# A change to a kernel

A Trainium2 kernel in Tile. Each change is traced through the code before it is run; then its result is given, and at the end why.

## The inputs

From the reference program:

~~~python
kernel_name = 'mk_prb_d2_jaxref_r4_e6f30c'
~~~

The reference program's inputs, by name, type and shape:

~~~text
L0_attn_x: float32 [8, 512, 256]
L0_attn_Wq: float32 [256, 1024]
L0_attn_bq: float32 [1024]
L0_attn_Wk: float32 [256, 1024]
L0_attn_bk: float32 [1024]
L0_attn_Wv: float32 [256, 1024]
L0_attn_bv: float32 [1024]
L0_attn_Wo: float32 [1024, 256]
L0_attn_bo: float32 [256]
L0_ffn_weight_int8: int8 [256, 256]
L0_ffn_weight_scale: float32 [256, 1]
L0_ffn_bias: float32 [256]
L1_attn_compare_left: float32 [256, 64]
L1_attn_compare_right: float32 [256, 64]
L1_attn_threshold: float32 [1]
L1_attn_gate_bias: float32 [1]
L1_ffn_W_r: float32 [256, 256]
L1_ffn_W_k: float32 [256, 256]
L1_ffn_W_v: float32 [256, 256]
L1_ffn_mu_r: float32 [256]
L1_ffn_mu_k: float32 [256]
~~~

## The kernel

This version passes the check below.

~~~python
from contextlib import ExitStack
import concourse.bass as bass
import concourse.tile as tile
from concourse import mybir
from concourse.masks import make_causal_mask, make_identity
from concourse._compat import with_exitstack
F32 = mybir.dt.float32
BF16 = mybir.dt.bfloat16
I8 = mybir.dt.int8
AF = mybir.ActivationFunctionType
ALU = mybir.AluOpType
AX = mybir.AxisListType
PSUM = bass.MemoryType.PSUM
P = 128
B, S, D = 8, 512, 256
H, L = 16, 64
NT = S // P
NK = D // P
NG = H // 4
NP = H // 2
KC = 64
WARM = 13
LN_EPS = 1e-5
Q_EPS = 1e-5
MASKED = -8e9
BIG = 3.0e38
Q = 32
NH = NP // 4
UNITS = ((15,), (14, 0), (13, 1), (12, 2), (11, 3), (10, 4), (9, 5), (8, 6), (7,))
RUNS = (UNITS[0:2], UNITS[2:4], UNITS[4:6], UNITS[6:8], UNITS[8:9])
PLACE = {i: n for n, i in enumerate(i for us in UNITS for i in us)}
BIAS = 2 * S
TURNS = BIAS + 3 * NP
ROUND = 12582912.0
@with_exitstack
def two_layers(
    ctx: ExitStack, tc, x, turns, Wq, Wk, Wv, Wo, w8, rows, sides, second, gates, out,
):
    nc = tc.nc
    const = ctx.enter_context(tc.tile_pool(name="const", bufs=1))
    big = ctx.enter_context(tc.tile_pool(name="big", bufs=2))
    small = ctx.enter_context(tc.tile_pool(name="small", bufs=8))
    xpool = ctx.enter_context(tc.tile_pool(name="xpool", bufs=1))
    far = ctx.enter_context(tc.tile_pool(name="far", bufs=1, space=bass.MemoryType.DRAM))
    ps = ctx.enter_context(tc.tile_pool(name="ps", bufs=8, space=PSUM))
    def bank(name):
        return ps.tile([P, S], F32, tag="b", name=name)
    def whole(name, columns=S):
        t = big.tile([P, NK * (S + 1)], F32, tag="big", name=name)
        return t[:, : NK * columns].rearrange("p (k n) -> p k n", k=NK)
    def tokens(b):
        return x[b].rearrange("(t p) c -> p t c", p=P)
    def output_tile(name):
        return xpool.tile([P, NT, D], F32, tag="x1", name=name, bufs=3)
    x1_far = [far.tile([P, NT * D], F32, name=f"x1f_{b}") for b in range(B - 1)]
    xn_far = [far.tile([P, NK * S], F32, name=f"xnf_{b}") for b in range(B)]
    def load_x(b, parts=1):
        t = xpool.tile([P, NT, D], F32, tag="x", name=f"x_{b}")
        for h in range(parts):
            rows = slice(h * NT // parts, (h + 1) * NT // parts)
            nc.sync.dma_start(t[:, rows, :], tokens(b)[:, rows, :])
        return t
    cs = const.tile([P, TURNS], F32, name="cs")
    wqkv = [const.tile([P, NG, NK, 4 * L], F32, name=f"w{n}") for n in "qkv"]
    def load_group(which, g, n=1):
        nc.sync.dma_start(wqkv[which][:, g : g + n], (Wq, Wk, Wv)[which][:, g : g + n])
    x_next = [load_x(0, 2)]
    load_group(0, 0)
    load_group(1, 0)
    nc.sync.dma_start(cs, turns)
    load_group(0, 1)
    load_group(1, 1)
    load_group(2, 0, 2)
    ident = const.tile([P, P], F32, name="ident")
    make_identity(nc, ident)
    warm = bank("warm")
    for _ in range(WARM):
        nc.tensor.matmul(warm[:, :P], ident, ident, start=True, stop=True)
    cmask = const.tile([P, S], F32, name="cmask")
    nc.gpsimd.memset(cmask, 0.0)
    for j in range(4):
        own = cmask[j * Q : j * Q + Q, S - Q :]
        nc.gpsimd.affine_select(
            out=own, in_=own, compare_op=ALU.is_ge, fill=MASKED, base=0,
            pattern=[[-1, Q]], channel_multiplier=1,
        )
    mhalf = const.tile([P, NT], F32, name="mhalf")
    nc.gpsimd.memset(mhalf, -0.5)
    crl = const.tile([P, NK, 2 * KC], F32, name="crl")
    w2 = wqkv[1].rearrange("p g k n -> p (g k n)")[:, : 3 * NK * D].rearrange(
        "p (j k n) -> p j k n", j=3, k=NK
    )
    gs = const.tile([P, 2 * NK + 2], F32, name="gs")
    nmus = const.tile([P, 2 * NK], F32, name="nmus")
    tg = gs[:, 2 * NK :]
    w8b = const.tile([P, NK, D], BF16, name="w8b")
    rw = const.tile([P, 3, D], F32, name="rw")
    bob = rw[:, 1, :]
    xs = const.tile([P, 2], F32, name="xs")
    def load_second():
        nc.scalar.dma_start(crl, sides.rearrange("(k p) n -> p k n", p=P))
        nc.scalar.dma_start(gs, gates)
    def spread_second():
        nc.vector.tensor_scalar(crl[:, :, :KC], crl[:, :, :KC], 1.0 / D**0.5, None, ALU.mult)
        nc.vector.tensor_scalar(nmus, gs[:, : 2 * NK], -1.0, 1.0, ALU.mult, ALU.add)
    def statistics(src, name, parts=1):
        st = small.tile([P, NT, 6], F32, tag="st", name=f"st_{name}", bufs=2)
        mv = small.tile([P, NT, 2], F32, tag="mv", name=f"mv_{name}", bufs=2)
        ve = small.tile([P, NT], F32, tag="ve", name=f"ve_{name}", bufs=2)
        rstd = small.tile([P, NT], F32, tag="rstd", name=f"rstd_{name}", bufs=2)
        for h in range(parts):
            rows = slice(h * NT // parts, (h + 1) * NT // parts)
            for t in range(NT)[rows]:
                nc.vector.bn_stats(st[:, t, :], src[:, t, :])
            for t in range(NT)[rows]:
                nc.vector.bn_aggr(mv[:, t, :], st[:, t, :])
            nc.vector.tensor_scalar(ve[:, rows], mv[:, rows, 1], LN_EPS, None, ALU.add)
            nc.gpsimd.tensor_tensor(rstd[:, rows], ve[:, rows], mhalf[:, rows], ALU.pow)
        return mv, rstd
    def normalise(src, dst, stats):
        mv, rstd = stats
        for t in range(NT):
            nc.vector.tensor_scalar(
                dst[:, t, :], src[:, t, :], mv[:, t, 0:1], rstd[:, t : t + 1],
                ALU.subtract, ALU.mult,
            )
    x1s = {}
    def fetch_output(b, dst):
        x1s[b] = dst
        nc.sync.dma_start(dst.rearrange("p t n -> p (t n)"), x1_far[b])
    def fetch_input(b, r):
        nc.sync.dma_start(r.rearrange("p a n -> p (a n)"), xn_far[b])
        return r
    def quantise(b, r, xq):
        r = r.rearrange("p a n -> p (a n)")
        xq_ = xq.rearrange("p k n -> p (k n)")
        nc.gpsimd.tensor_scalar(r, r, xs[:, 1:2], ROUND, ALU.mult, ALU.add)
        nc.gpsimd.tensor_scalar(xq_, r, -ROUND, -128.0, ALU.add, ALU.max)
        nc.gpsimd.tensor_scalar(xq_, xq_, 127.0, 127.0, ALU.min, ALU.min)
    def clip(r, xq):
        r = r.rearrange("p a n -> p (a n)")
        xq_ = xq.rearrange("p k n -> p (k n)")
        nc.vector.tensor_scalar(xq_, r, -ROUND, -128.0, ALU.add, ALU.max)
        nc.vector.tensor_scalar(xq_, xq_, 127.0, 127.0, ALU.min, ALU.min)
    def add_quantised(b, half, xq, u):
        rows = slice(2 * half, 2 * half + 2)
        acc = bank(f"acc_{b}_{half}").rearrange("p (j n) -> p j n", j=2)
        for j in range(2):
            tok = bass.ts(2 * half + j, P)
            for k in range(NK):
                nc.tensor.matmul(
                    acc[:, j, :], xq[:, k, tok], w8b[:, k, :], start=(k == 0), stop=(k == NK - 1)
                )
        u = u.rearrange("p (j n) -> p j n", j=2)
        for j in range(2):
            nc.vector.scalar_tensor_tensor(
                u[:, j, :], acc[:, j, :], xs[:, 0:1], rw[:, 0, :], ALU.mult, ALU.mult
            )
        nc.gpsimd.tensor_tensor(x1s[b][:, rows, :], x1s[b][:, rows, :], u, ALU.add)
    xns, xts, mixed, lr, pcs, sums = {}, {}, {}, {}, {}, {}
    def norm(b, dst):
        xns[b] = dst
        stats = statistics(x1s[b], f"b{b}")
        return lambda: normalise(x1s[b], dst, stats)
    def turn_input(b, dst):
        nc.vector.memset(dst[:, :, 0:1], 0.0)
        for k in range(NK):
            pb = bank(f"pyt_{b}_{k}")
            for t in range(NT):
                nc.tensor.transpose(
                    pb[:, bass.ts(t, P)], xns[b][:, t, bass.ts(k, P)], ident
                )
            nc.scalar.copy(dst[:, k, 1:], pb)
        xts[b] = dst
    def sides_of(b, one, two):
        pb = bank(f"plr_{b}")
        for k in range(NK):
            nc.tensor.matmul(
                pb, crl[:, k, :], xts[b][:, k, 1:], start=(k == 0), stop=(k == NK - 1)
            )
        nc.scalar.copy(one, pb)
        nc.sync.dma_start(two[:KC, :], one[KC:, :])
        nc.sync.dma_start(two[KC:, :], one[:KC, :])
        lr[b] = one, two
    first_sides = wqkv[0].rearrange("p g k n -> p (g k n)")[:, : 2 * S].rearrange(
        "p (t s) -> p t s", t=2
    )
    with ExitStack() as c0:
        c0.enter_context(tc.manual_schedule())
        def pool(name, bufs, **kw):
            return c0.enter_context(tc.tile_pool(name=name, bufs=bufs, **kw))
        work = pool("work", 1)
        qk = pool("qk", 4)
        prob = pool("prob", 4)
        attp = pool("att", 4)
        away = pool("away", 2, space=bass.MemoryType.DRAM)
        def line(name):
            return work.tile([P, S], F32, tag="w", name=name, bufs=2)
        wo = work.tile([P, NP, D], F32, name="wo")
        rest = {}
        def load_rest():
            rest[0] = work.tile([P, NK, D // 4], mybir.dt.int32, tag="xq", name="w8i")
            for dst, src in (
                (wo, Wo.rearrange("(c p) n -> p c n", p=P)),
                (rest[0], w8.rearrange("(k p) n -> p k n", p=P)),
                (rw, rows.to_broadcast([P, 3 * D]).rearrange("p (r n) -> p r n", r=3)),
            ):
                nc.scalar.dma_start(dst, src)
        def spread_rest():
            nc.vector.tensor_copy(w8b, rest.pop(0).bitcast(I8))
            nc.gpsimd.tensor_tensor(bob, bob, rw[:, 2, :], ALU.add)
        xnT = {}
        amax = work.tile([P, B], F32, name="amax")
        normed, seen = {}, {}
        def look_at(b):
            xt = x_next.pop(0)
            seen[b] = xt, statistics(xt, f"a{b}", parts=2 if b == 0 else 1)
        def prepare(b):
            xt, stats = seen.pop(b)
            normalise(xt, xt, stats)
            normed[b] = xt
            nc.vector.tensor_reduce(
                amax[:, b : b + 1], xt, AX.XY, ALU.max, apply_absolute_value=True
            )
        def transpose_x(b):
            xn = normed.pop(b)
            xnT[b] = whole(f"xnT_{b}")
            for k in range(NK):
                pb = bank(f"pxt_{b}_{k}")
                for t in range(NT):
                    nc.tensor.transpose(
                        pb[:, bass.ts(t, P)], xn[:, t, bass.ts(k, P)], ident
                    )
                nc.scalar.copy(xnT[b][:, k, :], pb)
            nc.sync.dma_start(xn_far[b], xnT[b].rearrange("p k n -> p (k n)"))
        spread = {}
        def greatest():
            m = small.tile([P, 1], F32, tag="m", name="m", bufs=1)
            nc.vector.tensor_reduce(m, amax, AX.X, ALU.max)
            spread[0] = line("mm")[:, :P]
            nc.vector.tensor_copy(spread[0], m.to_broadcast([P, P]))
        def scale_of_x():
            pb = bank("pmax")
            nc.tensor.transpose(pb[:, :P], spread.pop(0), ident)
            g = small.tile([P, 1], F32, tag="g", name="g", bufs=1)
            nc.vector.tensor_reduce(g, pb[:, :P], AX.X, ALU.max)
            nc.vector.tensor_scalar(xs[:, 0:1], g, 1.0 / 127.0, Q_EPS, ALU.mult, ALU.max)
            nc.vector.reciprocal(xs[:, 1:2], xs[:, 0:1])
        atts = {}
        def fetch(b):
            x1s[b] = output_tile(f"x1_{b}")
            nc.sync.dma_start(x1s[b], tokens(b))
        def add_biases(b):
            for t in range(NT):
                nc.gpsimd.tensor_tensor(x1s[b][:, t, :], x1s[b][:, t, :], bob, ALU.add)
        products = {}
        def output_product(at, half):
            pw = bank(f"pw_{at}_{half}").rearrange("p (j n) -> p j n", j=2)
            for j in range(2):
                tok = bass.ts(2 * half + j, P)
                for p in range(4):
                    nc.tensor.matmul(
                        pw[:, j, :], atts[at, p][:, tok], wo[:, 4 * (at % NH) + p, :],
                        start=(p == 0), stop=(p == 3),
                    )
            products[at, half] = pw
        def add_output(at, half):
            b, g = divmod(at, NH)
            rows = slice(2 * half, 2 * half + 2)
            nc.vector.tensor_tensor(
                x1s[b][:, rows, :], products.pop((at, half)), x1s[b][:, rows, :], ALU.add
            )
            if g == NH - 1 and half == 1 and b < B - 1:
                nc.sync.dma_start(x1_far[b], x1s[b].rearrange("p t n -> p (t n)"))
        def finish(at):
            for half in range(2):
                output_product(at, half)
                add_output(at, half)
        heads_of, vs = {}, {}
        evicted, stores = {}, {}
        def project_qk(at, which):
            b, g = divmod(at, NG)
            w = wqkv[which]
            l, y = (
                work.tile([P, 2, S], F32, tag=tag, name=f"{tag}_{at}_{which}", bufs=2) for tag in "ly"
            )
            for t in range(2):
                pb = bank(f"pq_{at}_{which}_{t}")
                for k in range(NK):
                    nc.tensor.matmul(
                        pb, w[:, g, k, bass.ts(t, P)], xnT[b][:, k, :],
                        start=(k == 0), stop=(k == NK - 1),
                    )
                bias = BIAS + which * NP + 2 * g + t
                nc.scalar.activation(l[:, t, :], pb, AF.Identity, bias=cs[:, bias : bias + 1])
            for n in range(4):
                nc.sync.dma_start(y[bass.ts(n ^ 1, Q)], l[bass.ts(n, Q)])
            evicted[at, which] = l, y
        def turn_qk(at, which):
            l, y = evicted.pop((at, which))
            h = qk.tile([P, 2, S], F32, tag=f"h{which}", name=f"h_{at}_{which}")
            for dst, src, table in ((h, l, cs[:, :S]), (y, y, cs[:, S : 2 * S])):
                nc.vector.tensor_tensor(
                    dst, src, table[:, None, :].to_broadcast([P, 2, S]), ALU.mult
                )
            nc.gpsimd.tensor_tensor(h, h, y, ALU.add)
            heads_of[at, which] = h
        def project_v(at):
            b, g = divmod(at, NH)
            stores[at] = away.tile([4, P, NT * P], F32, tag="v", name=f"va_{at}")
            for half in range(2):
                v = work.tile([P, 4, 2, P], F32, tag="v", name=f"v_{at}_{half}", bufs=2)
                for j in range(2):
                    pb = bank(f"pv_{at}_{half}_{j}")
                    for k in range(NK):
                        nc.tensor.matmul(
                            pb.rearrange("p (g n) -> p g n", g=2),
                            xnT[b][:, k, bass.ts(2 * half + j, P)],
                            wqkv[2][:, 2 * g : 2 * g + 2, k, :],
                            start=(k == 0), stop=(k == NK - 1),
                        )
                    nc.scalar.copy(v[:, :, j, :], pb.rearrange("p (r n) -> p r n", r=4))
                nc.sync.dma_start(
                    stores[at][:, :, half * 2 * P : half * 2 * P + 2 * P].rearrange("r p n -> p r n"),
                    v.rearrange("p r t n -> p r (t n)"),
                )
        def load_v(at):
            there = stores.pop(at)
            vs[at] = work.tile([P, 4, NT, P], F32, tag="vr", name=f"vr_{at}")
            for j in range(4):
                nc.sync.dma_start(
                    vs[at][j * Q : j * Q + Q].rearrange("p c t n -> p c (t n)"),
                    there[j].rearrange("(c k) n -> k c n", c=4),
                )
        scored, chances, turned, sums_of, weighed = {}, {}, {}, {}, {}
        def scores(at, run):
            for us in RUNS[run]:
                banks = [bank(f"sc_{at}_{us[0]}_{e}") for e in range(2)]
                col = 0
                for i in us:
                    n = Q * (i + 1)
                    scored[at, i] = [b[:, col : col + n] for b in banks]
                    for j in range(4):
                        q, k = (heads_of[2 * at + j // 2, which] for which in range(2))
                        for e in range(2):
                            rows = slice(e * L, e * L + L)
                            nc.tensor.matmul(
                                scored[at, i][e][j * Q : j * Q + Q, :],
                                q[rows, j % 2, bass.ts(i, Q)], k[rows, j % 2, :n],
                                start=True, stop=True,
                            )
                    col += n
        def soften(at, run):
            if at not in sums_of:
                sums_of[at] = [
                    small.tile([P, 2 * len(PLACE)], F32, tag=f"{n}16", name=f"{n}_{at}", bufs=2)
                    for n in ("nm", "sm", "rs")
                ]
            nm, sm, _ = sums_of[at]
            for us in RUNS[run]:
                if (at, run) == (last, 0):
                    p = qk.tile([P, 2, S], F32, tag="h0", name=f"p_{at}_{us[0]}")
                else:
                    p = prob.tile([P, 2, S], F32, tag="p", name=f"p_{at}_{us[0]}")
                col = 0
                for i in us:
                    n = Q * (i + 1)
                    chances[at, i] = p[:, :, col : col + n]
                    for e, sc in enumerate(scored.pop((at, i))):
                        c = 2 * PLACE[i] + e
                        nc.vector.tensor_tensor_reduce(
                            p[:, e, col : col + n], sc, cmask[:, S - n :], -1.0 / L**0.5, BIG,
                            ALU.add, ALU.min, nm[:, c : c + 1],
                        )
                        nc.scalar.activation(
                            p[:, e, col : col + n], p[:, e, col : col + n], AF.Exp,
                            bias=nm[:, c : c + 1], scale=-1.0, accum_out=sm[:, c : c + 1],
                        )
                    col += n
        def divide(at, run):
            _, sm, rs = sums_of[at]
            for us in RUNS[run]:
                first = 2 * PLACE[us[0]]
                which = slice(first, first + 2 * len(us))
                nc.vector.reciprocal(rs[:, which], sm[:, which])
                for i in us:
                    for e in range(2):
                        c = 2 * PLACE[i] + e
                        p = chances[at, i][:, e, :]
                        nc.gpsimd.tensor_scalar(p, p, rs[:, c : c + 1], 1.0, ALU.mult, ALU.mult)
        def pitch(c):
            return NT * 4 - 4 * c - 1
        def turn(at, run):
            if at not in turned:
                turned[at] = [
                    prob.tile([P, 2, 4 * pitch(c) + 1, Q], F32, tag=f"t{c}", name=f"t_{at}_{c}", bufs=1)
                    for c in range(NT)
                ]
            for i in (i for us in RUNS[run] for i in us):
                p = chances.pop((at, i))
                for c in range(i // 4 + 1):
                    n = min(4, i + 1 - 4 * c)
                    at_ = i - 4 * c
                    nc.vector.transpose(
                        turned[at][c][:, :, at_ : at_ + (n - 1) * pitch(c) + 1 : pitch(c), :],
                        p[:, :, c * P : c * P + n * Q].rearrange("p e (c n) -> p e c n", n=Q),
                    )
        def weigh(at):
            t = turned.pop(at)
            banks = [bank(f"av_{at}_{j}") for j in range(4)]
            for i in range(S // Q):
                c, m = divmod(i, 4)
                for j in range(4):
                    rows = slice(j * Q, j * Q + Q)
                    for e in range(2):
                        nc.tensor.matmul(
                            banks[j][e * L : e * L + L, i * Q :],
                            vs[at][rows, m, c, bass.ts(e, L)],
                            t[c][rows, e, m * pitch(c) + m : m * pitch(c) + NT * 4 - 4 * c, :],
                            start=(i == 0), stop=(i == S // Q - 1),
                        )
            weighed[at] = banks
        def keep_weighed(at):
            g = at % NH
            for j, av in enumerate(weighed.pop(at)):
                atts[at, j] = attp.tile([P, S], F32, tag="att", name=f"att_{at}_{j}")
                bv = BIAS + 2 * NP + 4 * g + j
                nc.scalar.activation(atts[at, j], av, AF.Identity, bias=cs[:, bv : bv + 1])
        cuts = {}
        def cut(pool_, shape, tag, n, length=NT * D):
            t = pool_.tile(shape, F32, tag=tag, name=f"cut_{tag}", bufs=1)
            axes = " ".join("abcd"[: len(shape) - 1])
            t = t.rearrange(f"p {axes} -> p ({axes})")
            cuts[tag] = [t[:, k * length : (k + 1) * length] for k in range(n)]
        def by_tokens(t):
            return t.rearrange("p (t n) -> p t n", t=NT)
        late = {}
        def fetch_late(b):
            if b < B - 1:
                tag, k = {2: ("vr", 0), 3: ("vr", 1), 4: ("t1", 0), 5: ("t1", 1), 6: ("t2", 0)}[b]
                fetch_output(b, by_tokens(cuts[tag][k]))
            if b > 2:
                late[b] = fetch_input(b, cuts["wo"][b % 2].rearrange("p (k n) -> p k n", k=NK))
        def round_late(b):
            r = late[b].rearrange("p a n -> p (a n)")
            nc.gpsimd.tensor_scalar(r, r, xs[:, 1:2], ROUND, ALU.mult, ALU.add)
        def clip_late(b):
            xq = work.tile([P, NK, S], BF16, tag="xq", name=f"xq_{b}")
            clip(late.pop(b), xq)
            return xq
        def complete(b, xq):
            for half in range(2):
                add_quantised(b, half, xq, line(f"u_{b}_{half}"))
        def mix_before(b, s):
            mx = work.tile([P, NK, S], F32, tag="yl"[s], name=f"mix_{b}_{s}", bufs=2)
            for k in range(NK):
                nc.scalar.activation(
                    mx[:, k, :], xts[b][:, k, :S], AF.Copy,
                    scale=nmus[:, s * NK + k : s * NK + k + 1],
                )
            mixed[b, s] = mx
        def mix_own(b, s):
            mx = mixed[b, s]
            for k in range(NK):
                nc.vector.scalar_tensor_tensor(
                    mx[:, k, :], xts[b][:, k, 1:], gs[:, s * NK + k : s * NK + k + 1], mx[:, k, :],
                    ALU.mult, ALU.add,
                )
        def compare(b):
            one, two = lr.pop(b)
            es = [qk.tile([P, 2, S], F32, tag="h0", name=f"e_{b}_{n}") for n in range(2)]
            nm = small.tile([P, NT], F32, tag="nm4", name=f"nm4_{b}", bufs=2)
            nb = small.tile([P, NT], F32, tag="nb4", name=f"nb4_{b}", bufs=2)
            sm = small.tile([P, NT], F32, tag="sm4", name=f"sm4_{b}", bufs=2)
            rs = small.tile([P, NT], F32, tag="rs4", name=f"rs4_{b}", bufs=2)
            cs_ = [bank(f"c_{b}_{i}") for i in range(NT)]
            for i in range(NT):
                left, right = (one, two) if i % 2 == 0 else (two, one)
                rows = slice(i % 2 * KC, i % 2 * KC + KC)
                nc.tensor.matmul(
                    cs_[i], left[rows, bass.ts(i, P)], right[rows, :], start=True, stop=True
                )
            for i, c in enumerate(cs_):
                nc.vector.tensor_reduce(nm[:, i : i + 1], c, AX.X, ALU.max, negate=True)
                if i % 2:
                    two_ = slice(i - 1, i + 1)
                    nc.vector.tensor_scalar(
                        nb[:, two_], nm[:, two_], tg[:, 1:2], tg[:, 1:2], ALU.subtract, ALU.add
                    )
            for i, c in enumerate(cs_):
                e = es[i // 2][:, i % 2, :]
                nc.scalar.activation(
                    e, c, AF.Exp, bias=nb[:, i : i + 1], accum_out=sm[:, i : i + 1]
                )
                nc.vector.scalar_tensor_tensor(
                    e, c, tg[:, 0:1], e, ALU.is_gt, ALU.mult
                )
            nc.vector.reciprocal(rs, sm)
            pcs[b], sums[b] = es, rs
        def key(b):
            xk = mixed.pop((b, 1))
            kk = prob.tile([P, NK, S], F32, tag="p", name=f"kk_{b}")
            for m in range(NK):
                pb = bank(f"pk_{b}_{m}")
                for k in range(NK):
                    nc.tensor.matmul(
                        pb, w2[:, 1, k, bass.ts(m, P)], xk[:, k, :],
                        start=(k == 0), stop=(k == NK - 1),
                    )
                nc.scalar.activation(kk[:, m, :], pb, AF.Relu)
                nc.gpsimd.tensor_tensor(kk[:, m, :], kk[:, m, :], kk[:, m, :], ALU.mult)
            return kk
        def gate(b):
            xr = mixed.pop((b, 0))
            r = prob.tile([P, NT, D], F32, tag="p", name=f"gate_{b}")
            for half in range(2):
                pb = bank(f"pg_{b}_{half}").rearrange("p (j n) -> p j n", j=2)
                for j in range(2):
                    for k in range(NK):
                        nc.tensor.matmul(
                            pb[:, j, :], xr[:, k, bass.ts(2 * half + j, P)], w2[:, 0, k, :],
                            start=(k == 0), stop=(k == NK - 1),
                        )
                nc.scalar.activation(r[:, 2 * half : 2 * half + 2, :], pb, AF.Sigmoid)
            return r
        def value(b, half, r, kk):
            rows = slice(2 * half, 2 * half + 2)
            pb = bank(f"pvv_{b}_{half}").rearrange("p (j n) -> p j n", j=2)
            for j in range(2):
                for k in range(NK):
                    nc.tensor.matmul(
                        pb[:, j, :], kk[:, k, bass.ts(2 * half + j, P)], w2[:, 2, k, :],
                        start=(k == 0), stop=(k == NK - 1),
                    )
            nc.vector.tensor_tensor(r[:, rows, :], pb, r[:, rows, :], ALU.mult)
            nc.gpsimd.tensor_tensor(r[:, rows, :], r[:, rows, :], x1s[b][:, rows, :], ALU.add)
        def turn_chances(b):
            es = pcs.pop(b)
            pt = [qk.tile([P, 2, NT, P], F32, tag="h1", name=f"ptc_{b}_{n}") for n in range(2)]
            for i in range(NT):
                tr = bank(f"trc_{b}_{i}").rearrange("p (m n) -> p m n", m=NT)
                for m in range(NT):
                    nc.tensor.transpose(tr[:, m, :], es[i // 2][:, i % 2, bass.ts(m, P)], ident)
                if i % 2 == 0:
                    nc.scalar.copy(pt[i // 2][:, i % 2], tr)
                else:
                    nc.vector.tensor_copy(pt[i // 2][:, i % 2], tr)
            return pt
        def end(b, ats, pt, r, y):
            rs, xn = sums[b], xns[b]
            for at in ats:
                po = bank(f"po_{b}_{at}").rearrange("p (j n) -> p j n", j=2)
                for j in range(2):
                    for m in range(NT):
                        nc.tensor.matmul(
                            po[:, j, :], pt[at // 2][:, j, m, :], xn[:, m, :],
                            start=(m == 0), stop=(m == NT - 1),
                        )
                for j in range(2):
                    i = at + j
                    nc.vector.scalar_tensor_tensor(
                        y[:, i, :], po[:, j, :], rs[:, i : i + 1], r[:, i, :],
                        ALU.mult, ALU.add,
                    )
                    if b == B - 1:
                        nc.sync.dma_start(out[b].rearrange("(t p) c -> p t c", p=P)[:, i, :], y[:, i, :])
                if b < B - 1:
                    nc.sync.dma_start(
                        out[b].rearrange("(t p) c -> p t c", p=P)[:, at : at + 2, :], y[:, at : at + 2, :]
                    )
        last = B * NH - 1
        def project(at, which):
            for half in range(2):
                project_qk(2 * at + half, which)
        look_at(0)
        prepare(0)
        transpose_x(0)
        project_qk(0, 0)
        project_qk(0, 1)
        turn_qk(0, 0)
        project_qk(1, 0)
        turn_qk(0, 1)
        x_next.append(load_x(1))
        project_qk(1, 1)
        for which in (1, 0, 2):
            load_group(which, 2, 2)
        turn_qk(1, 0)
        project_v(0)
        turn_qk(1, 1)
        look_at(1)
        prepare(1)
        project_qk(2, 1)
        project_qk(2, 0)
        scores(0, 0)
        soften(0, 0)
        turn_qk(2, 1)
        divide(0, 0)
        project_qk(3, 1)
        load_v(0)
        load_rest()
        load_second()
        turn_qk(2, 0)
        project_qk(3, 0)
        scores(0, 1)
        soften(0, 1)
        turn(0, 0)
        divide(0, 1)
        for at in range(last):
            b, g = divmod(at, NH)
            two = at + 2 <= last
            if at >= 1:
                if g == 0 and b < B - 1:
                    fetch(b)
                if at in (last - 3, last - 2):
                    s_ = at - last + 3
                    fetch_output(s_, output_tile(f"x1e_{s_}"))
                    xnl = fetch_input(s_, work.tile([P, NK, S], F32, tag="xnl", name=f"xnl_{s_}"))
                scores(at, 0)
                turn(at - 1, 4)
                soften(at, 0)
                if at == last - 3:
                    scale_of_x()
                weigh(at - 1)
                keep_weighed(at - 1)
                turn_qk(2 * at + 2, 1)
                load_v(at)
                divide(at, 0)
                turn_qk(2 * at + 3, 1)
                if at == last - 2:
                    first_norm = norm(0, xpool.tile([P, NT, D], F32, tag="x", name="yn_0"))
                scores(at, 1)
                soften(at, 1)
                turn(at, 0)
            if g == 1 and b + 2 < B:
                look_at(b + 2)
            if at >= 1:
                divide(at, 1)
                project(at + 1, 0)
            elif at == 0:
                project_v(1)
            if at in (last - 3, last - 2):
                xq = work.tile([P, NK, S], BF16, tag="xq", name=f"xq_{s_}")
                quantise(s_, xnl, xq)
            if at == 0:
                turn_qk(3, 1)
            scores(at, 2)
            soften(at, 2)
            if at >= 1:
                turn_qk(2 * at + 2, 0)
            turn(at, 1)
            divide(at, 2)
            if g == 1 and b + 2 < B:
                prepare(b + 2)
            if at == last - 1:
                turn_qk(2 * at + 3, 0)
            if at >= 1:
                project_v(at + 1)
            else:
                transpose_x(1)
                x_next.append(load_x(2))
            if at == last - 1:
                break
            scores(at, 3)
            soften(at, 3)
            turn_qk(2 * at + 3, 0)
            turn(at, 2)
            divide(at, 3)
            if g == 0 and 1 <= b < B - 1:
                transpose_x(b + 1)
                if b + 2 < B:
                    x_next.append(load_x(b + 2))
            if at in (last - 3, last - 2):
                for half in range(2):
                    add_quantised(s_, half, xq, line(f"u_{s_}_{half}"))
            if 1 <= at < last - 1:
                finish(at - 1)
            if at == last - 2:
                first_norm()
            scores(at, 4)
            soften(at, 4)
            turn(at, 3)
            if two:
                project(at + 2, 1)
            divide(at, 4)
            if at == 0:
                spread_rest()
                spread_second()
                fetch(0)
            if g == 0 and b < B - 1:
                add_biases(b)
            if at == last - 4:
                greatest()
        at = last
        scores(at - 1, 3)
        soften(at - 1, 3)
        nc.sync.dma_start(w2, second.rearrange("j (k p) n -> p j k n", p=P))
        turn(at - 1, 2)
        divide(at - 1, 3)
        scores(at - 1, 4)
        soften(at - 1, 4)
        output_product(at - 2, 0)
        scores(at, 0)
        soften(at, 0)
        add_output(at - 2, 0)
        divide(at - 1, 4)
        output_product(at - 2, 1)
        turn_input(0, whole("yt_0", S + 1))
        for s in (1, 0):
            mix_before(0, s)
        turn(at - 1, 3)
        turn(at - 1, 4)
        add_output(at - 2, 1)
        fetch(B - 1)
        late[2] = fetch_input(2, work.tile([P, NK, S], F32, tag="xnl", name="xnl_2"))
        divide(at, 0)
        scores(at, 1)
        soften(at, 1)
        weigh(at - 1)
        for s in (1, 0):
            mix_own(0, s)
        stats_1 = statistics(x1s[1], "b1")
        divide(at, 1)
        keep_weighed(at - 1)
        load_v(at)
        add_biases(B - 1)
        turn(at, 0)
        scores(at, 2)
        soften(at, 2)
        sides_of(0, first_sides[:, 0, :], first_sides[:, 1, :])
        turn(at, 1)
        divide(at, 2)
        scores(at, 3)
        soften(at, 3)
        for half in range(2):
            output_product(at - 1, half)
        turn(at, 2)
        divide(at, 3)
        for half in range(2):
            add_output(at - 1, half)
        scores(at, 4)
        soften(at, 4)
        turn(at, 3)
        divide(at, 4)
        kk = key(0)
        turn(at, 4)
        r = gate(0)
        round_late(2)
        weigh(at)
        xq = clip_late(2)
        keep_weighed(at)
        cut(work, [P, 4, NT, P], "vr", 2)
        fetch_late(2)
        cut(prob, [P, 2, 4 * pitch(0) + 1, Q], "t0", 3)
        xns[1] = by_tokens(cuts["t0"][1])
        normalise(x1s[1], xns[1], stats_1)
        for half in range(2):
            value(0, half, r, kk)
        compare(0)
        finish(at)
        for b in range(B):
            if b == 0:
                cut(prob, [P, 2, 4 * pitch(1) + 1, Q], "t1", 2)
                cut(prob, [P, 2, 4 * pitch(2) + 1, Q], "t2", 1)
                cut(work, [P, NP, D], "wo", 2)
            if b + 3 < B:
                fetch_late(b + 3)
            if b > 0:
                compare(b)
                kk = key(b)
            if b + 1 < B:
                turn_input(b + 1, whole(f"yt_{b + 1}", S + 1))
            if b > 0 and b + 2 < B:
                xq = clip_late(b + 2)
            if b == 0:
                pt = turn_chances(b)
            elif b + 1 < B:
                mix_before(b + 1, 1)
                mix_own(b + 1, 1)
            if b > 0:
                r = gate(b)
            if b + 1 < B:
                sides_of(
                    b + 1, *(attp.tile([P, S], F32, tag="att", name=f"lr_{b + 1}_{n}") for n in range(2))
                )
            if b == 0:
                mix_before(1, 1)
                mix_own(1, 1)
            if b + 1 < B:
                mix_before(b + 1, 0)
            if b > 0:
                for half in range(2):
                    value(b, half, r, kk)
            if b + 3 < B:
                round_late(b + 3)
            if b > 0:
                pt = turn_chances(b)
            if b + 2 < B:
                complete(b + 2, xq)
            if b + 1 < B:
                mix_own(b + 1, 0)
            y = work.tile([P, NT, D], F32, tag="v", name=f"y_{b}", bufs=2)
            end(b, (0,), pt, r, y)
            if b + 2 < B:
                normal = norm(b + 2, by_tokens(cuts["t0"][(b + 2) % 3]))
            end(b, (2,), pt, r, y)
            if b + 2 < B:
                normal()
def _layouts(i):
    import numpy as np
    def groups(a):
        return np.asarray(a).reshape(NK, P, NG, 4 * L).transpose(1, 2, 0, 3)
    def heads(a, n):
        return np.asarray(a).reshape(n, H, L // 2, 2).transpose(0, 1, 3, 2).reshape(n, H * L)
    def cols(a):
        return np.asarray(a).reshape(-1, P).T
    def side(names, axis):
        return np.concatenate([np.asarray(i[n]) for n in names], axis=axis)
    angle = np.arange(S, dtype=np.float32)[None, :] * (
        np.float32(1.0)
        / np.float32(10000.0) ** (np.float32(2.0) * np.arange(L // 2, dtype=np.float32) / np.float32(L))
    )[:, None]
    return {
        "x": i["L0_attn_x"],
        "turns": np.concatenate(
            [np.tile(np.cos(angle), (4, 1)),
             np.tile(np.concatenate([-np.sin(angle), np.sin(angle)]), (2, 1)),
             cols(heads(i["L0_attn_bq"], 1)), cols(heads(i["L0_attn_bk"], 1)), cols(i["L0_attn_bv"])],
            axis=1,
        ),
        "Wq": groups(heads(i["L0_attn_Wq"], D)), "Wk": groups(heads(i["L0_attn_Wk"], D)),
        "Wv": groups(i["L0_attn_Wv"]), "Wo": i["L0_attn_Wo"],
        "w8": np.ascontiguousarray(np.asarray(i["L0_ffn_weight_int8"]).T).view(np.int32),
        "rows": np.concatenate(
            [np.asarray(i[n]).reshape(1, D) for n in ("L0_ffn_weight_scale", "L0_ffn_bias", "L0_attn_bo")],
            axis=1,
        ),
        "sides": side(("L1_attn_compare_left", "L1_attn_compare_right"), 1),
        "second": np.stack([np.asarray(i[f"L1_ffn_W_{n}"]).T for n in "rkv"]),
        "gates": np.concatenate(
            [cols(i["L1_ffn_mu_r"]), cols(i["L1_ffn_mu_k"]),
             np.tile(side(("L1_attn_threshold", "L1_attn_gate_bias"), 0).reshape(1, 2), (P, 1))],
            axis=1,
        ),
    }
def kernel(**inputs):
    import numpy as np
    import concourse.bacc as bacc
    from concourse.bass_utils import run_bass_kernel_spmd
    nc = bacc.Bacc("TRN2", target_bir_lowering=False, num_devices=1)
    arrays, args = {}, []
    for name, a in _layouts(inputs).items():
        a = np.ascontiguousarray(a)
        arrays[f"in_{name}"] = a
        args.append(
            nc.dram_tensor(f"in_{name}", a.shape, mybir.dt.from_np(a.dtype), kind="ExternalInput").ap()
        )
    args.append(nc.dram_tensor("out_0", (B, S, D), F32, kind="ExternalOutput").ap())
    with tile.TileContext(nc) as tc:
        two_layers(tc, *args)
    r = run_bass_kernel_spmd(nc, [arrays], core_ids=[0])
    return r.results[0]["out_0"]
~~~

## The check

Each version is built for the chip and then run in the instruction-level simulator with its race detector on. The run must end, and the outputs must be finite and agree with the reference within bounds. A version can fail by a data race, a semaphore race, a deadlock, NaN or inf, wrong values, a read of memory that it has not written, or a refusal by the build. The simulator fills memory that was never written with NaN and refuses most reads of bytes that still belong to an earlier tile. Tile gives a tile its slot at its first write; tiles of one tag take their slots in the order in which the code first writes them, while other ready work may be reordered; a deadlock over slots is found when the kernel is built. The race detector takes semaphore waits and drains, with what follows from them, as order. Queue order serves between TensorE's matmuls and transposes, except in the row-tile case below; on another engine it does not order a compute instruction's write after an earlier compute instruction's read, whatever the distance. It also counts as data races, when nothing orders them, two engines on one PSUM bank and 32-partition quadrant, reads included; two matmuls from different row tiles of one tiling mode into one bank and quadrant; and two Pool instructions in which different Q7 cores both read or both write the same 16 partitions, the cores being counted from each operand's start partition. A wait on an engine's compute instruction covers its earlier compute instructions. Most reads of SBUF or PSUM bytes last written under another tensor's name are refused, padding included.

## Change 1, to the kernel above

~~~diff
--- before.py
+++ after.py
@@ -34,7 +34,7 @@
 ROUND = 12582912.0
 @with_exitstack
 def two_layers(
-    ctx: ExitStack, tc, x, turns, Wq, Wk, Wv, Wo, w8, rows, sides, second, gates, out,
+    ctx: ExitStack, tc, x, xt, turns, Wq, Wk, Wv, Wo, w8, rows, sides, second, gates, out,
 ):
     nc = tc.nc
     const = ctx.enter_context(tc.tile_pool(name="const", bufs=1))
@@ -54,6 +54,7 @@
         return xpool.tile([P, NT, D], F32, tag="x1", name=name, bufs=3)
     x1_far = [far.tile([P, NT * D], F32, name=f"x1f_{b}") for b in range(B - 1)]
     xn_far = [far.tile([P, NK * S], F32, name=f"xnf_{b}") for b in range(B)]
+    stats_far = [far.tile([1, 2 * S], F32, name=f"sf_{b}") for b in range(B)]
     def load_x(b, parts=1):
         t = xpool.tile([P, NT, D], F32, tag="x", name=f"x_{b}")
         for h in range(parts):
@@ -222,6 +223,8 @@
             nc.vector.tensor_reduce(
                 amax[:, b : b + 1], xt, AX.XY, ALU.max, apply_absolute_value=True
             )
+        def keep_input(b):
+            nc.sync.dma_start(xn_far[b], xnT[b].rearrange("p k n -> p (k n)"))
         def transpose_x(b):
             xn = normed.pop(b)
             xnT[b] = whole(f"xnT_{b}")
@@ -232,7 +235,30 @@
                         pb[:, bass.ts(t, P)], xn[:, t, bass.ts(k, P)], ident
                     )
                 nc.scalar.copy(xnT[b][:, k, :], pb)
-            nc.sync.dma_start(xn_far[b], xnT[b].rearrange("p k n -> p (k n)"))
+            keep_input(b)
+        def send_statistics(b):
+            for n, t in enumerate((seen[b][1][0][:, :, 0], seen[b][1][1])):
+                nc.sync.dma_start(
+                    stats_far[b][0, n * S : n * S + S].rearrange("(t p) -> p t", p=P), t
+                )
+        def load_turned(b):
+            xnT[b] = whole(f"xnT_{b}")
+            nc.sync.dma_start(xnT[b].rearrange("p k n -> p (k n)"), xt[b])
+        def spread_statistics(b):
+            seen[b] = xpool.tile([P, 2, S], F32, tag="x", name=f"stats_{b}")
+            nc.sync.dma_start(
+                seen[b].rearrange("p r n -> p (r n)"), stats_far[b].to_broadcast([P, 2 * S])
+            )
+        def prepare_turned(b):
+            t = seen.pop(b)
+            for n, op in enumerate((ALU.subtract, ALU.mult)):
+                nc.vector.tensor_tensor(
+                    xnT[b], xnT[b], t[:, n, None, :].to_broadcast([P, NK, S]), op
+                )
+            nc.vector.tensor_reduce(
+                amax[:, b : b + 1], xnT[b], AX.XY, ALU.max, apply_absolute_value=True
+            )
+            keep_input(b)
         spread = {}
         def greatest():
             m = small.tile([P, 1], F32, tag="m", name="m", bufs=1)
@@ -650,7 +676,7 @@
             turn(at, 1)
             divide(at, 2)
             if g == 1 and b + 2 < B:
-                prepare(b + 2)
+                send_statistics(b + 2)
             if at == last - 1:
                 turn_qk(2 * at + 3, 0)
             if at >= 1:
@@ -665,10 +691,11 @@
             turn_qk(2 * at + 3, 0)
             turn(at, 2)
             divide(at, 3)
-            if g == 0 and 1 <= b < B - 1:
-                transpose_x(b + 1)
-                if b + 2 < B:
-                    x_next.append(load_x(b + 2))
+            if g == 0 and 1 <= b and b + 2 < B:
+                x_next.append(load_x(b + 2))
+            if g == 1 and b + 2 < B:
+                load_turned(b + 2)
+                spread_statistics(b + 2)
             if at in (last - 3, last - 2):
                 for half in range(2):
                     add_quantised(s_, half, xq, line(f"u_{s_}_{half}"))
@@ -682,6 +709,8 @@
             if two:
                 project(at + 2, 1)
             divide(at, 4)
+            if g == 1 and b + 2 < B:
+                prepare_turned(b + 2)
             if at == 0:
                 spread_rest()
                 spread_second()
@@ -821,6 +850,7 @@
     )[:, None]
     return {
         "x": i["L0_attn_x"],
+        "xt": np.asarray(i["L0_attn_x"]).reshape(B, S, NK, P).transpose(0, 3, 2, 1).reshape(B, P, NK * S),
         "turns": np.concatenate(
             [np.tile(np.cos(angle), (4, 1)),
              np.tile(np.concatenate([-np.sin(angle), np.sin(angle)]), (2, 1)),
~~~

### Trace

1. The diff, hunk by hunk.
   - The signature gains `xt` after `x`.
   - `stats_far`: eight DRAM tiles [1, 1024] in pool `far`.
   - `keep_input(b)`: the old store of `xnT[b]` to `xn_far[b]`, given a name. `transpose_x` calls it.
   - `send_statistics`: two DMAs, mean (stride 2 in `mv`) and `rstd`, both [128, 4], into `stats_far[b]`.
   - `load_turned`: tag `big`, one DMA from `xt[b]`.
   - `spread_statistics`: tag `x`, [P, 2, S], from a broadcast of `stats_far[b]`.
   - `prepare_turned`: two Vector `tensor_tensor` in place on `xnT[b]`, a reduce into `amax`, then `keep_input`.
   - Main loop: `prepare(b + 2)` becomes `send_statistics(b + 2)`. The later `transpose_x(b + 1)` goes, `load_x(b + 2)` stays, and `load_turned`, `spread_statistics` and `prepare_turned` enter at g == 1.
   - `_layouts` gains `"xt"` in second place.

2. Arguments. `args` follows the dict order x, xt, turns, ..., and the signature reads `x, xt, turns`. The two agree.

3. Layout of `xt`. The reshape gives (B, S, NK, P) with channel c = 128k + p. The transpose (0, 3, 2, 1) gives (B, P, NK, S), flattened to [8, 128, 1024]. `transpose_x` puts token 128t + q at column 128t + q of block k, channel on the partition. `xt[b]` therefore has the same form as `xnT[b]` (view p k n, 2 × 512), before normalisation.

4. Loop arithmetic. NH = 2 and last = 15. Batches 0 and 1 still use `prepare` and `transpose_x`: `transpose_x(1)` runs at at = 0 and pops `normed[1]`. Are batches 2..7 all produced? g == 1 and b + 2 < 8 gives at = 1, 3, 5, 7, 9, 11, making batches 2..7. Nothing pops `normed` for those any more.

5. `x_next`. At at = 0 `load_x(2)` is appended, and `look_at(2)` pops it at at = 1. At at = 2 (b = 1) the condition `g == 0 and 1 <= b and b + 2 < B` loads 3, popped at at = 3. At at = 10 (b = 5) it loads 7, popped at at = 11. At at = 12, b + 2 = 8, so nothing is loaded. The list never runs dry.

6. Tag `x`, one slot. The order of first writes is x_0, x_1, x_2, stats_2, x_3, stats_3, ..., x_7, stats_7, yn_0. Does x_2 have a reader after stats_2 is written? `send_statistics` reads `mv` and `rstd`, not x. The only readers are the `bn_stats` in `look_at`, earlier in the code. stats_2 is last read by `prepare_turned(2)` at the end of at = 1, and `load_x(3)` follows at at = 2. yn_0 is written at at = 13, while stats_7 ended at at = 11. Every release precedes the next first write. The size is 2 × 512 × 4 = 4096 bytes against 4 × 256 × 4 = 4096, so the slot does not grow.

7. Tag `big`, two slots. xnT_2 is written at at = 1 and takes xnT_0's slot. The last readers of xnT_0 are `project_qk(3, 0)` before the loop and `project_v(1)` at at = 0. Could at = 1 still read it? `project(2, 0)` is qk 4 and 5, batch 1. `project_v(2)` is batch 1, and `project(3, 1)` is qk 6 and 7, batch 1. It does not.

8. A middle and the last trip of the same tag. xnT_5 comes at at = 7 over xnT_3. At at = 7, `project(8, 0)`, `project_v(8)` and `project(9, 1)` use batch 4. Batch 3's last reads are `project(7, 0)` and `project_v(7)` at at = 6. xnT_7 comes at at = 11 over xnT_5: `project(12, 0)` and `project(13, 1)` are batch 6, and batch 5 ended at at = 10. `yt_0` then takes xnT_6's slot, last read by `project_v(13)` at at = 12. No slot wait points forward, so no deadlock arises here.

9. First read of the normalised data. Batch 2 is first read by `project(4, 1)` at at = 2, and `prepare_turned(2)` stands at the end of at = 1. At the other end, batch 7 is first read by `project(14, 1)` at at = 12, after at = 11. The name is in place and the bytes are written under it.

10. `seen[b]`. `look_at` stores (xt, (mv, rstd)). `seen[b][1][0][:, :, 0]` is the mean and `seen[b][1][1]` is rstd. `spread_statistics` overwrites the entry after both sends, and `prepare_turned` pops the new tile. The indices match.

11. Are the bytes of `stats_far` in token order and complete? n = 0 covers elements 0..511 and n = 1 covers 512..1023. `"(t p) -> p t"` puts (p, t) at 128t + p, which is the token number. Row 0 of the spread tile is the mean and row 1 is rstd, in the order of `ALU.subtract, ALU.mult`. The broadcast reads exactly the 1024 written elements.

12. Order through DRAM. The Trainium skill says two DMAs are not ordered by their queue, so the spread needs the sends' completion. `stats_far[b]` is a pool tile, so its accesses are tracked and Tile emits the waits. `mv` and `rstd` have two slots each, and the sends count as accessors before a release. The race closes on that tracking.

13. Legality of the sends. The DRAM side has partition step 1 and inner step 128, and the SBUF side takes its partitions from dim 0. The Trainium skill says a strided last dim lowers to one descriptor per element: 512 per DMA, 32 per engine plus completion, far below 65,535. It is slow, yet allowed. Whether the builder asks for an explicit permission is not visible in the printed lines.

14. Vector operands. `t[:, n, None, :].to_broadcast([P, NK, S])` has the form of the cosine table in `turn_qk`. All operands are in SBUF from partition 0, so the quadrants are equal. Output and first input are the same pattern, element on element. A wait between the two dependent operations comes from Tile.

15. Values. (x − mean) rounded to fp32, then times rstd, is the old formula. `amax[:, b]` is now a maximum per channel rather than per token. Does anything need it per token? `greatest` reduces across columns and `scale_of_x` across partitions, so only the global maximum survives. At at = 11 `prepare_turned(7)` stands before `greatest()`, so all eight columns are written.

16. `xn_far[b]` is stored by `keep_input` after normalisation and is still written for every b. Fetches of 0 and 1 come at at = 12 and 13, the others later. PSUM use only shrinks: the `pxt` banks for batches 2..7 go, and no added line opens a bank.

17. Weighing. No certain fault was met. The riskiest new access is the round trip through `stats_far` with its element-wise store, closed by the tracked DRAM tile and by the (t p) indexing of step 11. What remains is a possible builder objection to the strided DMA or to the mixed int/None index. The forecast is that the version passes.

Verdict before the run: it passes the check (chance of passing: 83 in 100).

### Result

The version passed the check. It also gave the right result on a Trainium2 chip.

## Why change 1 passed

A near version deadlocked:

~~~text
DeadlockException: Deadlock detected!
Tile x_2_716 (needed by I-717, InstDMACopy from kernel.py::62) is waiting for a slot of tag 'x' of pool 'xpool' (bufs=1); all of that tag's slots are held by x_2_637.
Tile sc_1_11_0_1111 (needed by I-1113, InstMatmult from kernel.py::373) is waiting for a slot of tag 'b' of pool 'ps' (bufs=8); all of that tag's slots are held by pq_4_0_0_1085, pq_4_0_1_1089, pq_5_0_0_1099, pq_5_0_1_1103, sc_1_12_0_1010, sc_1_12_1_1011, sc_1_13_0_992, sc_1_13_1_993.
If the tiles on a line above must be live at the same time, raise bufs= for their tag or give some of them another tag.
  line 888, in kernel: with tile.TileContext(nc) as tc:
~~~

From that version to this one:

~~~diff
--- before.py
+++ after.py
@@ -692,5 +692,5 @@
             turn(at, 2)
             divide(at, 3)
-            if g == 0 and b + 2 < B:
+            if g == 0 and 1 <= b and b + 2 < B:
                 x_next.append(load_x(b + 2))
             if g == 1 and b + 2 < B:
~~~

The single slot of tag `x` could break most easily. `load_x(2)` already runs at `at == 0`, in the `else` branch next to `transpose_x(1)`. Its slot comes free only after the `bn_stats` of `look_at(2)` at `at == 1`.

`if g == 0 and 1 <= b and b + 2 < B:` keeps the condition false at `at == 0`. It then loads batches 3 to 7 at `at` = 2, 4, 6, 8, 10, each after `prepare_turned` of the trip before has read the last `stats_` tile.

The near version lacks `1 <= b`, so `load_x(2)` runs twice at `at == 0`. The message shows this: I-717 needs x_2_716 while x_2_637 holds the one slot. The release lies ahead in the code. Likely, later `nc.sync` copies such as those filling `y` stay behind I-717, so Vector's `turn_qk` work ahead of `look_at(2)` cannot go on. The message also shows `scores(1, 2)` short of banks, held by `pq_4` and `pq_5` tiles and older scores.

The deciding rule is that a one-slot tag's next tile waits until the earlier tile's last reader has run, and that under `tc.manual_schedule()` an instruction that has to wait holds up everything written after it on its engine. The message names the two waiting tiles and the holders of their slots; the links between them are read from the code. The kernel before the change was protected by `1 <= b < B - 1`.

The trace in hindsight. The forecast was right. Steps 5 and 6 decided it: the recount gives one `load_x` per batch, x_2 popped at `at` = 1, x_3 written at `at` = 2 and popped at `at` = 3, and alternating x and `stats_` tiles in one slot. Step 5 quotes the guard, though it does not say what `b == 0` would do without it. The pass settles the doubts of steps 13 and 17: the builder accepts the strided statistics store and the mixed `t[:, n, None, :]` index. The correct chip run agrees with the DRAM round trip of step 12, which had rested on Tile's tracking of a DRAM pool tile.

To carry over. When a loop condition around a load is rewritten and the first trip already loads in another branch, list every first write of the one-slot tag over the first trips, and check that each earlier tile's last reader stands before the next write in the code.
